# A change to a kernel

A Trainium2 kernel in raw Bass. Each change is traced through the code before it is run; then its result is given, and at the end why.

## The inputs

From the reference program:

~~~python
kernel_name = 'mk_adaln_ffn_d2_seqx_r8_1f5007'
~~~

The reference program's inputs, by name, type and shape:

~~~text
x: float32 [64, 32, 512]
cond_128: float32 [64, 128]
fside_S_0: float32 [32]
L0_cond_weight: float32 [32, 8, 9]
L0_cond_c_weight: float32 [32, 128]
L0_ffn_weight: float32 [512, 512]
L1_cond_W0: float32 [128, 128]
L1_cond_b0: float32 [128]
L1_cond_W1: float32 [128, 128]
L1_cond_b1: float32 [128]
L1_cond_W2: float32 [128, 8]
L1_cond_b2: float32 [8]
L1_cond_weight: float32 [8, 32, 32, 1]
L1_cond_bias_k: float32 [8, 32]
L1_ffn_kernel: bool [512, 512]
L1_ffn_scale: float32 []
~~~

## The kernel

This version passes the check below. Parts that the changes do not touch are left out, as marked.

~~~python
from contextlib import ExitStack
import concourse.bass as bass
from concourse import mybir
P = 128
F32 = mybir.dt.float32
F32R = mybir.dt.float32r
F16 = mybir.dt.float16
U8 = mybir.dt.uint8
ALU = mybir.AluOpType
ACT = mybir.ActivationFunctionType
AX_X = mybir.AxisListType.X
QMAX = 127.0
HALF_BIAS = 1536.0
ROUND = 1.5 * 2.0 ** 23 + 0x6600
TINY = 1.2e-38
def adaln_ffn(nc, x, cond, fside, conv_w, cond_w, ffn0_w, w0, b0, w1, b1, w2, b2, mix_w, mix_b,
              ffn1_w, ffn1_scale, out):
    B, C, L = x.shape
    D = cond.shape[1]
    _, CG, TAPS = conv_w.shape
    G = C // CG
    NK = w2.shape[1]
    NB = P // C
    NT = B // NB
    LC = L // P
    PAD = TAPS // 2
    SH = 2
    MS = (TAPS + 1) // SH
    CH = C // 2
    GH = G // 2
    NR = P // (CH * SH)
    HL = L // SH
    XW = L + 2 * PAD
    OL = P // C
    OH = C // OL
    NQ = B * C // 512
    NX = 2
    NX1 = 6
    NH = 3
    WARM = (9, 3, 4)
    assert D == P and CH * SH == C and NR == 4 and MS * SH == TAPS + 1 and NT == 16 and NQ == 4
    x_rows = x.rearrange("b c l -> (b c) l")
    out_rows = out.rearrange("b c l -> (b c) l")
    with ExitStack() as ctx:
        def sb(name, shape, dt=F32):
            return ctx.enter_context(nc.sbuf_tensor(name, shape, dt))
        def sem(name):
            return ctx.enter_context(nc.semaphore(name))
        ident = sb("ident", [P, P])
        ident_h = sb("ident_h", [P, P], F16)
        ones = sb("ones", [P, P])
        ones_r = sb("ones_r", [2, P], F32R)
        ones_h = sb("ones_h", [P, 512], F16)
        half_col = sb("half_col", [P, 1])
        table_col = sb("table_col", [P, 2])
# ... lines 56 to 58 left out
        low_high = sb("low_high", [P, 2])
        ident_p = sb("ident_p", [P, P], F16)
        conv_raw = sb("conv_raw", [C, CG, TAPS])
        conv_spread = sb("conv_spread", [C, SH, MS, G, CG, SH])
        conv_st = sb("conv_st", [P, MS, CH, SH])
        fside_row = sb("fside_row", [1, C])
        fside_rep = sb("fside_rep", [1, 2, NB, CH, SH])
        bias_col = sb("bias_col", [P, 2, NT])
        cond_raw = sb("cond_raw", [B, D])
        cond_w_raw = sb("cond_w_raw", [C, D])
        cond_T = sb("cond_T", [D, B])
        cond_wT = sb("cond_wT", [D, 2, NB, CH, SH])
        q_raw = sb("q_raw", [P, LC, L])
        q_round = sb("q_round", [P, LC, L])
        q_max = sb("q_max", [P, 3, LC])
        q_inv = sb("q_inv", [P, LC])
        wq = sb("wq", [P, LC, L], F16)
        w_scale = sb("w_scale", [P, L])
# ... lines 77 to 89 left out
        att_s = sb("att_s", [B, 4])
        att_T = sb("att_T", [NK, B])
        aggb = sb("aggb", [B, 2, C], F32R)
        aggb_row = sb("aggb_row", [2, B * C], F32R)
        aggb_bc = sb("aggb_bc", [P, NT, P])
        mix = sb("mix", [P, NT, P])
        agg_sb = sb("agg_sb", [P, OH * B])
        xs = sb("xs", [P, NX, 2, NB, XW])
        ysb = sb("ysb", [P, 4, 2, HL])
        row_max = sb("row_max", [P, 2, 2, 2])
        row_swap = sb("row_swap", [P, 2, 2, 2])
        row_both = sb("row_both", [P, 2, 2, 2])
        c_scale = sb("c_scale", [P, 2, 2, 2])
# ... lines 103 to 113 left out
        z_lo = sb("z_lo", [P, NH, L], F32R)
        res = sb("res", [P, 4, L])
        ps = ctx.enter_context(nc.psum_tensor("ps", [P, 8, 512], F32))
        Y = [ps[:, r, :] for r in range(NR)]
        TURN, ACC, Z, FIN = ps[:, 4, :], ps[:, 5, :], ps[:, 6, :], ps[:, 7, :]
        SMALL = Z
        QTURN = [ACC, TURN]
        WSC = ps[:, 2:4, 256:512]
        IDLE = FIN[:, 0:256]
        warm_set = sem("warm_set"); pads_set = sem("pads_set"); consts_set = sem("consts_set")
        ident_part = sem("ident_part"); ident_ready = sem("ident_ready"); ident_h_ready = sem("ident_h_ready")
        mask_part = sem("mask_part"); mask_ready = sem("mask_ready"); fold_ready = sem("fold_ready"); gelu_table = sem("gelu_table")
        rowm_part = sem("rowm_part"); rowm_ready = sem("rowm_ready"); low_high_ready = sem("low_high_ready")
        mix_zeroed = sem("mix_zeroed"); sign_ready = sem("sign_ready"); spread_zeroed = sem("spread_zeroed")
        cond_in = sem("cond_in"); cond_w_in = sem("cond_w_in"); conv_in = sem("conv_in"); fside_in = sem("fside_in")
        q_in = [sem(f"q_in{a}") for a in range(LC)]
        sign_in = sem("sign_in"); scale_in = sem("scale_in")
        w0_in = sem("w0_in"); b0_in = sem("b0_in"); w1_in = sem("w1_in"); b1_in = sem("b1_in")
        w2_in = sem("w2_in"); b2_in = sem("b2_in"); mixk_in = sem("mixk_in"); mixb_in = sem("mixb_in")
        cond_turned = sem("cond_turned"); cond_copied = sem("cond_copied")
        spread_ready = sem("spread_ready"); conv_turned = sem("conv_turned"); conv_copied = sem("conv_copied")
        ctx_ready = sem("ctx_ready"); fside_copied = sem("fside_copied"); bias_copied = sem("bias_copied")
        h_mm = sem("h_mm"); h_ready = sem("h_ready")
        logits_mm = sem("logits_mm"); soft_step = sem("soft_step"); exp_ready = sem("exp_ready")
        att_ready = sem("att_ready"); att_turned = sem("att_turned"); att_copied = sem("att_copied")
        aggb_mm = sem("aggb_mm"); aggb_hi = sem("aggb_hi"); aggb_lo = sem("aggb_lo"); aggb_rows = sem("aggb_rows")
        agg_mm = sem("agg_mm"); agg_copied = sem("agg_copied"); agg_in = sem("agg_in"); agg_spread = sem("agg_spread"); bc_mm = sem("bc_mm"); bc_copied = sem("bc_copied")
        q_maxima = sem("q_maxima"); q_scales = sem("q_scales"); q_floored = sem("q_floored")
        q_inverted = sem("q_inverted"); q_rounded = sem("q_rounded"); q_turned = sem("q_turned")
        wq_ready = sem("wq_ready"); wsc_mm = sem("wsc_mm"); wsc_ready = sem("wsc_ready")
        x_in = [[[sem(f"x_in{s}{q}{h}") for h in range(2)] for q in range(2)] for s in range(NX)]
        xr_in = [sem(f"xr_in{s}") for s in range(4)]
        stored = [sem(f"stored{s}") for s in range(4)]
        conv_done = sem("conv_done"); y_ready = sem("y_ready"); max_done = sem("max_done")
# ... lines 148 to 153 left out
        res_ready = sem("res_ready")
        def need(eng, s, value):
            if value > 0:
                eng.wait_ge(s, value)
        def slot(t):
            return t // 4 % NX
        def mix_block(b, ol):
            return mix[C * b:C * (b + 1), :, C * b + ol:C * (b + 1):OL]
        def agg_block(b, ol, src=FIN):
            return src[C * ol:C * (ol + 1), :].rearrange("p (o t b) -> p b t o", o=OH, b=NB)[:, b]
        def load_shift(eng, t, s):
            q, h = t // 2 % 2, t % 2
            eng.dma_start(xs[64 * h + s:64 * (h + 1):SH, slot(t), q, :, PAD - s:PAD - s + L],
                          x[NB * t:NB * (t + 1)].rearrange("b c l -> c b l")).then_inc(x_in[slot(t)][q][h], 16)
        block = ctx.enter_context(nc.Block())
        @block.sync
        def _(sp):
            def load_x(t, s):
                need(sp, conv_done, t // 2 - 2 * NX + 1)
                load_shift(sp, t, s)
            def load_rows(t):
                need(sp, x1_ready, t - 3)
                sp.dma_start(xr[:, t % 4, :], x_rows[P * t:P * (t + 1), :]).then_inc(xr_in[t % 4], 16)
            def store(t):
                sp.wait_ge(res_ready, t + 1)
                sp.dma_start(out_rows[P * t:P * (t + 1), :], res[:, t % 4, :]).then_inc(stored[t % 4], 16)
            sp.wait_ge(pads_set, 2)
            load_x(0, 0)
            load_x(0, 1)
            for a in range(LC):
                if a == 2:
                    sp.wait_ge(x_in[0][0][0], 32)
                sp.dma_start(q_raw[:, a, :], ffn0_w[P * a:P * (a + 1), :]).then_inc(q_in[a], 16)
            sp.wait_ge(q_in[0], 16)
            load_x(2, 0)
            sp.wait_ge(q_in[1], 16)
            load_x(2, 1)
            sp.wait_ge(q_in[2], 16)
            load_x(3, 0)
            sp.wait_ge(q_in[3], 16)
            load_x(3, 1)
            sp.wait_ge(x_in[0][1][0], 32)
            load_rows(0)
            sp.dma_start(sign_raw[:], ffn1_w.rearrange("(a p) f -> p a f", p=P)).then_inc(sign_in, 16)
            sp.wait_ge(x_in[0][1][1], 32)
            load_rows(1)
            sp.dma_start(scale_col[:], ffn1_scale.partition_broadcast(P)).then_inc(scale_in, 16)
            sp.wait_ge(xr_in[0], 16)
            load_x(4, 0)
            sp.wait_ge(sign_in, 16)
            load_x(4, 1)
            sp.wait_ge(xr_in[1], 16)
            load_x(5, 0)
            load_x(5, 1)
            sp.wait_ge(x_in[1][0][0], 32)
            load_rows(2)
            load_rows(3)
            sp.wait_ge(x_in[1][0][1], 32)
            load_x(6, 0)
            sp.wait_ge(xr_in[2], 16)
            load_x(6, 1)
            sp.wait_ge(xr_in[3], 16)
            load_x(7, 0)
            load_x(7, 1)
            for t in range(4, NT + 5):
                if t + 4 < NT:
                    load_x(t + 4, 0)
                    load_x(t + 4, 1)
                if t < NT:
                    load_rows(t)
                if 0 <= t - 5 < NT:
                    store(t - 5)
            for s in range(4):
                sp.wait_ge(stored[s], 16 * (NT // 4))
        @block.tensor
        def _(pe):
            def warm(n, out):
                for _ in range(n):
                    pe.matmul(out, ones_h[:, 0:P], ones_h[:, 0:out.shape[-1]], start=True, stop=True)
            def hidden1():
                pe.wait_ge(w0_in, 16)
                pe.matmul(SMALL[:, 0:B], w0_sb[:], cond_T[:, 0:B], start=True, stop=True).then_inc(h_mm, 1)
            def hidden2():
                pe.wait_ge(h_ready, 1)
                pe.wait_ge(w1_in, 16)
                pe.matmul(SMALL[:, B:2 * B], w1_sb[:], hid[:, 0, :], start=True, stop=True).then_inc(h_mm, 1)
            def logits():
                pe.wait_ge(h_ready, 2)
                pe.wait_ge(w2_in, 16)
                pe.matmul(SMALL[0:B, 2 * B:2 * B + NK], hid[:, 1, :], w2_sb[:], start=True, stop=True)\
                  .then_inc(logits_mm, 1)
            def ffn0_weights(a):
                pe.wait_ge(q_rounded, a + 1)
                need(pe, wq_ready, a - 1)
                for ih in range(2):
                    for p in range(2):
                        first = 4 * P * ih + 2 * p
                        mm = pe.transpose(QTURN[a % 2].bitcast(F16)[:, P * (2 * ih + p):P * (2 * ih + p + 1)],
                                          q_round[:, a, :].bitcast(F16)[:, first:first + 4 * P - 3:4], ident_h[:])
                mm.then_inc(q_turned, 1)
            def ffn0_scales():
                pe.wait_ge(q_scales, 2)
                for a in range(LC):
                    mm = pe.matmul(WSC[:, a // 2, P * (a % 2):P * (a % 2 + 1)],
                                   q_max[:, 1, a:a + 1].to_broadcast([P, P]), ident[:],
                                   start=True, stop=True)
                mm.then_inc(wsc_mm, 1)
            def attention():
                pe.wait_ge(att_ready, 1)
                pe.transpose(SMALL[0:NK, 3 * B:4 * B], att[:, 2, :], ident[0:B, 0:B]).then_inc(att_turned, 1)
            def mixing_weights():
                pe.wait_ge(att_copied, 1)
                pe.wait_ge(mixk_in, 16)
                pe.wait_ge(mixb_in, 16)
                pe.matmul(SMALL[0:B, 4 * B:4 * B + C], att_T[:], mixb[:], start=True, stop=True).then_inc(aggb_mm, 1)
                for h in range(OH):
                    mm = pe.matmul(FIN[:, B * h:B * (h + 1)],
                                   mixk[:, OL * h:OL * (h + 1), :].rearrange("k o c -> k (o c)"), att_T[:],
                                   start=True, stop=True)
                mm.then_inc(agg_mm, 1)
            def spread_bias(n, last_turn):
                pe.wait_ge(aggb_rows, 32)
                pe.wait_ge(consts_set, 3)
                if n == 0:
                    pe.wait_ge(agg_copied, 2)
                else:
                    pe.wait_ge(xq_ready, last_turn + 1)
                pe.matmul(FIN if n == 0 else TURN, ones_r[:], aggb_row[:, 512 * n:512 * (n + 1)], start=True, stop=True).then_inc(bc_mm, 1)
            def conv_inputs(n, qs):
                for q in qs:
                    for h in range(2):
                        pe.wait_ge(x_in[n % NX][q][h], 32 * (n // NX + 1))
                need(pe, y_ready, 2 * (4 * n + 2 * qs[0]))
            def conv_step(n, qs, m):
                for r in range(NR):
                    for j in range(NB):
                        mm = pe.matmul(Y[r][C * j:C * (j + 1), HL * qs[0]:HL * (qs[-1] + 1)],
                                       conv_st[C * r:C * (r + 1), m].rearrange("k o p -> k (o p)"),
                                       xs[C * r:C * (r + 1), n % NX, qs[0]:qs[-1] + 1, j, SH * m:SH * m + L - 1:SH],
                                       start=(m == 0), stop=(m == MS - 1), tile_position=(C * r, C * j))
                return mm
            def conv(n, qs):
                conv_inputs(n, qs)
                for m in range(MS):
                    mm = conv_step(n, qs, m)
                mm.then_inc(conv_done, 1)
            def turn_tile(t):
                pe.wait_ge(quant_done, t + 1)
                need(pe, xq_ready, t)
                if t in (4, 5, 6):
                    pe.wait_ge(bc_copied, t - 2)
                for g in range(2):
                    for ih in range(2):
                        first = 2 * P * ih
                        turned = TURN[:, 2 * P * ih:2 * P * (ih + 1)].rearrange("i (p j g o) -> i g p j o", p=SH, j=NB, g=2)
                        mm = pe.matmul(turned[:, g], rounded[:, t % 4, g, :].bitcast(F16)[:, first:first + 2 * P:2],
                                       ident_p[:], start=True, stop=True)
                mm.then_inc(turn_done, 1)
            def ffn0_tile(t):
                pe.wait_ge(xq_ready, t + 1)
                need(pe, delta_ready, t)
                for c in range(LC):
                    mm = pe.matmul(ACC, xq[:, t % 2, P * c:P * (c + 1)], wq[:, c, :], start=(c == 0), stop=(c == LC - 1))
                mm.then_inc(ffn0_done, 1)
            def mix_tile(t):
                pe.wait_ge(x1_ready, t + 1)
                need(pe, z_ready, t)
                for c in range(LC):
                    mm = pe.matmul(Z[:, P * c:P * (c + 1)], x1[:, t % NX1, P * c:P * (c + 1)], mix[:, t, :],
                                   start=True, stop=True)
                mm.then_inc(mix_done, 1)
            def ffn1_tile(t):
                pe.wait_ge(hi_ready, t + 1)
                need(pe, res_ready, t)
                for c in range(LC):
                    pe.matmul(FIN, z_hi[:, t % NH, P * c:P * (c + 1)], sign[:, c, :], start=(c == 0), stop=False)
                pe.wait_ge(lo_ready, t + 1)
                for c in range(LC):
                    mm = pe.matmul(FIN, z_lo[:, t % NH, P * c:P * (c + 1)], sign[:, c, :], start=False,
                                   stop=(c == LC - 1))
                mm.then_inc(ffn1_done, 1)
            pe.wait_ge(warm_set, 1)
            warm(WARM[0], ACC)
            pe.wait_ge(fold_ready, 1)
            pe.wait_ge(spread_ready, SH * SH)
            for p in range(SH):
                for m in range(MS):
                    at = CH * (MS * p + m)
                    mm = pe.matmul(FIN[0:2 * C, at:at + CH], conv_spread[:, p, m].rearrange("o g c s -> o (g c s)"), fold[:],
                                   start=True, stop=True)
            mm.then_inc(conv_turned, 1)
            pe.wait_ge(ident_ready, 1)
            pe.wait_ge(cond_in, 16)
            pe.wait_ge(cond_w_in, 16)
            pe.transpose(TURN[:, 0:B], cond_raw[:], ident[0:B, 0:B])
            pe.transpose(TURN[:, B:B + C], cond_w_raw[:], ident[0:C, 0:C]).then_inc(cond_turned, 1)
            warm(WARM[1], ACC)
            pe.wait_ge(conv_copied, 2)
            conv_inputs(0, [0])
            conv_step(0, [0], 0)
            pe.wait_ge(cond_copied, 3)
            hidden1()
            conv_step(0, [0], 1)
            pe.wait_ge(fside_copied, 2)
            for g in range(2):
                at = 256 + B * g
                pe.matmul(FIN[:, at:at + B],
                          cond_wT[:, g].rearrange("d j o p -> d (j o p)"),
                          cond_T[:], start=True, stop=False)
                mm = pe.matmul(FIN[:, at:at + B],
                               fside_rep[:, g].rearrange("a j o p -> a (j o p)"),
                               ones[0:1, 0:B], start=False, stop=True)
            mm.then_inc(ctx_ready, 1)
            conv_step(0, [0], 2)
            conv_step(0, [0], 3)
            hidden2()
            conv_step(0, [0], 4).then_inc(conv_done, 1)
            pe.wait_ge(ident_h_ready, 2)
            pe.wait_ge(bias_copied, 1)
            ffn0_weights(0)
            logits()
            warm(WARM[2], IDLE)
            ffn0_weights(1)
            warm(WARM[2], IDLE)
            ffn0_weights(2)
            warm(WARM[2], IDLE)
            pe.wait_ge(y_ready, 4)
            ffn0_scales()
            ffn0_weights(3)
            attention()
            conv_inputs(0, [1])
            pe.wait_ge(wsc_ready, 1)
            conv_step(0, [1], 0)
            mixing_weights()
            conv_step(0, [1], 1)
            conv_step(0, [1], 2)
            pe.wait_ge(wq_ready, LC)
            turn_tile(0)
            conv_step(0, [1], 3)
            conv_step(0, [1], 4).then_inc(conv_done, 1)
            ffn0_tile(0)
            turn_tile(1)
            ffn0_tile(1)
            pe.wait_ge(agg_copied, 2)
            pe.wait_ge(agg_spread, 2 * NB)
            spread_bias(0, 1)
            mix_tile(0)
            pe.wait_ge(bc_copied, 1)
            pe.wait_ge(sign_ready, 1)
            for t in range(4, NT + 5):
                if t % 2 == 0 and t < NT:
# ... lines 405 to 416 left out
        def _(dve):
# ... lines 418 to 420 left out
            dve.memset(conv_spread[:].rearrange("o p m g c s -> o (p m g c s)"), 0.0).then_inc(spread_zeroed, 1)
            dve.memset(ones[:], 1.0).then_inc(consts_set, 1)
            dve.memset(ones_r[:].bitcast(F32), 1.0).then_inc(consts_set, 1)
            dve.memset(half_col[:], -HALF_BIAS).then_inc(consts_set, 1)
            def conv_weights():
                dve.wait_ge(ident_ready, 1)
                dve.tensor_tensor(fold[:], ident[0:C, 0:CH], ident[0:C, CH:C], ALU.add).then_inc(fold_ready, 1)
                dve.wait_ge(mask_ready, 1)
                dve.wait_ge(conv_in, 16)
                dve.wait_ge(spread_zeroed, 1)
                for p in range(SH):
# ... lines 432 to 439 left out
            def conv_copy():
                dve.wait_ge(conv_turned, 1)
                for h in range(2):
                    dve.tensor_copy(conv_st[64 * h:64 * (h + 1)],
                                    FIN[0:2 * C, 0:SH * MS * CH].rearrange("k (p m o) -> k m o p", p=SH, m=MS))\
                       .then_inc(conv_copied, 1)
            def conv_bias():
                dve.wait_ge(ctx_ready, 1)
                for j in range(NB):
                    rows = slice(C * j, C * (j + 1))
                    last = dve.tensor_copy(bias_col[rows], FIN[rows, 256:256 + 2 * B].rearrange("r (g t j) -> r j g t", g=2, j=NB)[:, j])
                last.then_inc(bias_copied, 1)
            def ffn0_maximum(a):
                dve.wait_ge(q_in[a], 16)
                dve.tensor_reduce(q_max[:, 0, a:a + 1], q_raw[:, a, :], AX_X, ALU.max, apply_absolute_value=True)\
                   .then_inc(q_maxima, 1)
            def ffn0_inverses(h):
                a = slice(2 * h, 2 * h + 2)
                dve.wait_ge(q_maxima, 2 * h + 2)
                dve.tensor_scalar(q_max[:, 2, a], q_max[:, 0, a], 1.0 / QMAX, TINY, ALU.mult, ALU.max).then_inc(q_floored, 1)
                dve.tensor_scalar(q_max[:, 1, a], q_max[:, 0, a], 1.0 / QMAX, None, ALU.mult).then_inc(q_scales, 1)
                dve.wait_ge(q_floored, h + 1)
                dve.reciprocal(q_inv[:, a], q_max[:, 2, a]).then_inc(q_inverted, 1)
            def ffn0_scales():
                dve.wait_ge(wsc_mm, 1)
                dve.tensor_copy(w_scale[:].rearrange("p (h f) -> p h f", h=2), WSC).then_inc(wsc_ready, 1)
            def softmax_first():
                dve.wait_ge(logits_mm, 1)
                dve.wait_ge(b2_in, 16)
                dve.tensor_tensor(att[:, 0, :], SMALL[0:B, 2 * B:2 * B + NK], b2_rows[:], ALU.add).then_inc(soft_step, 1)
                dve.wait_ge(soft_step, 1)
                dve.tensor_reduce(att_s[:, 0:1], att[:, 0, :], AX_X, ALU.max).then_inc(soft_step, 1)
                dve.wait_ge(soft_step, 2)
                dve.tensor_scalar(att_s[:, 1:2], att_s[:, 0:1], -1.0, None, ALU.mult).then_inc(soft_step, 1)
            def softmax_second():
                dve.wait_ge(exp_ready, 1)
                dve.reciprocal(att_s[:, 3:4], att_s[:, 2:3]).then_inc(soft_step, 1)
                dve.wait_ge(soft_step, 4)
                dve.tensor_scalar(att[:, 2, :], att[:, 1, :], att_s[:, 3:4], None, ALU.mult).then_inc(att_ready, 1)
            def attention_copy():
                dve.wait_ge(att_turned, 1)
                dve.tensor_copy(att_T[:], SMALL[0:NK, 3 * B:4 * B]).then_inc(att_copied, 1)
            def mixed_bias():
                dve.wait_ge(aggb_mm, 1)
                dve.tensor_copy(aggb[:, 0, :], SMALL[0:B, 4 * B:4 * B + C]).then_inc(aggb_hi, 1)
                dve.wait_ge(aggb_hi, 1)
                dve.tensor_tensor(aggb[:, 1, :], SMALL[0:B, 4 * B:4 * B + C], aggb[:, 0, :].bitcast(F32), ALU.subtract)\
                   .then_inc(aggb_lo, 1)
            def mixing_weights():
                dve.wait_ge(mix_zeroed, 1)
                dve.wait_ge(agg_mm, 1)
                for b in range(NB):
                    last = dve.tensor_copy(mix_block(b, OL - 1), agg_block(b, OL - 1))
                last.then_inc(agg_copied, 1)
            def maxima(t):
                q, h = t // 2 % 2, t % 2
                dve.wait_ge(y_ready, 2 * t + 2)
                need(dve, quant_done, t - 3)
                dve.tensor_reduce(row_max[:, q, h, :], ysb[:, t % 4], AX_X, ALU.max, apply_absolute_value=True)\
                   .then_inc(max_done, 1)
            def scales(t, n):
                q, hs = t // 2 % 2, slice(t % 2, t % 2 + n)
                flat = lambda a: a[:, q, hs, :].rearrange("r h g -> r (h g)")
                done = t + n
                dve.wait_ge(max_done, done)
                dve.stream_shuffle(flat(row_swap), flat(row_max), [i ^ 1 for i in range(32)]).then_inc(swap_done, n)
                dve.wait_ge(swap_done, done)
                dve.scalar_tensor_tensor(out=flat(row_both), in0=flat(row_max), scalar=QMAX * TINY, in1=flat(row_swap),
                                         op0=ALU.max, op1=ALU.max).then_inc(both_done, n)
                dve.wait_ge(both_done, done)
                dve.tensor_scalar(flat(c_scale), flat(row_both), 1.0 / QMAX, None, ALU.mult).then_inc(cscale_done, n)
                dve.wait_ge(cscale_done, done)
                dve.reciprocal(flat(c_inv), flat(c_scale)).then_inc(cinv_done, n)
                dve.stream_shuffle(flat(n_scale), flat(c_scale), [2 * (i % 16) for i in range(32)]).then_inc(nscale_done, n)
                dve.wait_ge(nscale_done, done)
                dve.tensor_scalar(n_high[:, q, hs], n_scale[:, q, hs, 1], low_high[:, 1:2], None, ALU.mult)\
                   .then_inc(nhigh_done, n)
                dve.wait_ge(nhigh_done, done)
                dve.scalar_tensor_tensor(out=a_scale[:, t:t + n], in0=n_scale[:, q, hs, 0], scalar=low_high[:, 0:1],
                                         in1=n_high[:, q, hs], op0=ALU.mult, op1=ALU.add).then_inc(ascale_done, n)
            def dequantise(t):
                dve.wait_ge(ffn0_done, t + 1)
                dve.wait_ge(ascale_done, t + 1)
                need(dve, x1_ready, t - 1)
                dve.scalar_tensor_tensor(out=delta[:, t % 2, :], in0=ACC, scalar=a_scale[:, t:t + 1],
                                         in1=w_scale[:], op0=ALU.mult, op1=ALU.mult).then_inc(delta_ready, 1)
            def mix_bias(t):
                dve.wait_ge(mix_done, t + 1)
                dve.wait_ge(bc_copied, t // 4 + 1)
                need(dve, hi_ready, t - 1)
                need(dve, lo_ready, t - 1)
                dve.tensor_tensor(z[:, t % 2, :].rearrange("p (c r) -> p c r", c=LC),
                                  Z.rearrange("p (c r) -> p c r", c=LC),
                                  aggb_bc[:, t:t + 1, :].to_broadcast([P, LC, P]), ALU.add).then_inc(z_ready, 1)
            def result(t):
                dve.wait_ge(ffn1_done, t + 1)
                need(dve, stored[t % 4], 16 * (t // 4))
                dve.scalar_tensor_tensor(out=res[:, t % 4, :], in0=FIN, scalar=scale_col[:, 0:1],
                                         in1=x1[:, t % NX1, :], op0=ALU.mult, op1=ALU.add).then_inc(res_ready, 1)
            conv_weights()
            conv_copy()
            dve.wait_ge(cond_turned, 1)
            dve.tensor_copy(cond_T[:], TURN[:, 0:B]).then_inc(cond_copied, 1)
            for g in range(2):
                own = TURN[:, B + CH * g:B + CH * (g + 1)]
                dve.tensor_copy(cond_wT[:, g],
                                own.unsqueeze(1).unsqueeze(3).to_broadcast([D, NB, CH, SH])).then_inc(cond_copied, 1)
            dve.wait_ge(fside_in, 16)
            for g in range(2):
                own = fside_row[:, CH * g:CH * (g + 1)]
                dve.tensor_copy(fside_rep[:, g], own.unsqueeze(1).unsqueeze(3).to_broadcast([1, NB, CH, SH])).then_inc(fside_copied, 1)
            conv_bias()
            dve.wait_ge(rowm_ready, 1)
            dve.tensor_reduce(low_high[:], row_mask[:].rearrange("r (k h) -> r h k", h=2), AX_X, ALU.add)\
               .then_inc(low_high_ready, 1)
            dve.wait_ge(low_high_ready, 1)
            ffn0_maximum(0)
            ffn0_maximum(1)
            ffn0_inverses(0)
            ffn0_maximum(2)
            ffn0_maximum(3)
            ffn0_inverses(1)
            softmax_first()
            maxima(0)
            maxima(1)
            ffn0_scales()
            scales(0, 2)
            softmax_second()
            attention_copy()
            mixed_bias()
            mixing_weights()
            maxima(2)
            maxima(3)
            scales(2, 2)
            dequantise(0)
# ... lines 575 to 585 left out
                if t % 2 == 0 and t < NT:
                    maxima(t + 1)
                if 2 <= t - 2 < NT:
                    dequantise(t - 2)
        @block.scalar
        def _(act):
            act.dma_start(conv_raw[:], conv_w).then_inc(conv_in, 16)
            act.wait_ge(pads_set, 2)
            load_shift(act, 1, 0)
            load_shift(act, 1, 1)
            act.dma_start(cond_raw[:], cond).then_inc(cond_in, 16)
            act.dma_start(cond_w_raw[:], cond_w).then_inc(cond_w_in, 16)
            act.dma_start(w0_sb[:], w0).then_inc(w0_in, 16)
            act.dma_start(b0_col[:], b0.rearrange("(c a) -> c a", a=1)).then_inc(b0_in, 16)
            act.dma_start(w1_sb[:], w1).then_inc(w1_in, 16)
            act.dma_start(b1_col[:], b1.rearrange("(c a) -> c a", a=1)).then_inc(b1_in, 16)
            act.wait_ge(consts_set, 3)
            act.activation(table_col[:, 0:1], half_col[:], ACT.Gelu).then_inc(gelu_table, 1)
            def hidden(n, bias_in, bias):
                act.wait_ge(h_mm, n + 1)
                act.wait_ge(bias_in, 16)
                act.activation(hid[:, n, :], SMALL[:, B * n:B * (n + 1)], ACT.Gelu, bias=bias).then_inc(h_ready, 1)
            def ffn0_weights(a):
                act.wait_ge(q_turned, a + 1)
                act.activation(wq[:, :, P * a:P * (a + 1)],
                               QTURN[a % 2].bitcast(F16)[:, 0:L].rearrange("p (c f) -> p c f", c=LC),
                               ACT.Identity, bias=half_col[:, 0:1]).then_inc(wq_ready, 1)
            def exponentials():
                act.wait_ge(soft_step, 3)
                act.activation(att[:, 1, :], att[:, 0, :], ACT.Exp, bias=att_s[:, 1:2],
                               accum_out=att_s[:, 2:3]).then_inc(exp_ready, 1)
            def mixing_weights():
                act.wait_ge(mix_zeroed, 1)
                act.wait_ge(agg_mm, 1)
                act.activation(agg_sb[0:2 * C], FIN[0:2 * C], ACT.Copy).then_inc(agg_in, 1)
                for b in range(NB):
                    last = act.activation(mix_block(b, OL - 2), agg_block(b, OL - 2), ACT.Copy)
                last.then_inc(agg_copied, 1)
            def spread_bias(n):
                act.wait_ge(bc_mm, n + 1)
                act.activation(aggb_bc[:, 4 * n:4 * (n + 1), :].rearrange("p t r -> p (t r)"), FIN if n == 0 else TURN, ACT.Copy)\
                   .then_inc(bc_copied, 1)
            def convolved(t, g):
                act.wait_ge(conv_done, t // 2 + 1)
                act.wait_ge(bias_copied, 1)
                need(act, quant_done, t - 3)
                act.activation(ysb[:, t % 4, g, :], Y[2 * (t % 2) + g][:, HL * (t // 2 % 2):HL * (t // 2 % 2 + 1)],
                               ACT.Identity, bias=bias_col[:, g, t:t + 1]).then_inc(y_ready, 1)
            def quantised(t):
                act.wait_ge(turn_done, t + 1)
                need(act, ffn0_done, t - 1)
                act.activation(xq[:, t % 2, :], TURN, ACT.Identity, bias=half_col[:, 0:1])\
                   .then_inc(xq_ready, 1)
            def high_part(t):
                act.wait_ge(z_ready, t + 1)
                need(act, ffn1_done, t - NH + 1)
                act.activation(z_hi[:, t % NH, :], z[:, t % 2, :], ACT.Copy).then_inc(hi_ready, 1)
            hidden(0, b0_in, b0_col[:, 0:1])
            hidden(1, b1_in, b1_col[:, 0:1])
            convolved(0, 0)
            convolved(0, 1)
            ffn0_weights(0)
            convolved(1, 0)
            convolved(1, 1)
            ffn0_weights(1)
            ffn0_weights(2)
            exponentials()
            ffn0_weights(3)
            quantised(0)
            mixing_weights()
            quantised(1)
            convolved(2, 0)
            convolved(2, 1)
            convolved(3, 0)
            convolved(3, 1)
            spread_bias(0)
# ... lines 662 to 678 left out
        def _(pool):
            nc.gpsimd.memset(ident[:], 0.0).then_inc(ident_part, 1)
            pool.wait_ge(ident_part, 1)
            nc.gpsimd.affine_select(out=ident[:], in_=ident[:], compare_op=ALU.not_equal, fill=1.0, base=0,
                                    pattern=[[-1, P]], channel_multiplier=1).then_inc(ident_ready, 1)
            nc.gpsimd.memset(group_mask[:], 1.0).then_inc(mask_part, 1)
            pool.wait_ge(mask_part, 1)
            nc.gpsimd.affine_select(out=group_mask[:], in_=group_mask[:], compare_op=ALU.is_ge, fill=0.0, base=0,
                                    pattern=[[-CG, G]], channel_multiplier=1).then_inc(mask_part, 1)
# ... lines 688 to 704 left out
            nc.gpsimd.affine_select(out=row_mask[:], in_=row_mask[:], compare_op=ALU.is_ge, fill=0.0,
                                    base=CH - 1, pattern=[[CH, 2 * NR]], channel_multiplier=-1).then_inc(rowm_ready, 1)
            nc.gpsimd.memset(mix[:], 0.0).then_inc(mix_zeroed, 1)
            for a in range(LC):
                pool.wait_ge(q_inverted, a // 2 + 1)
                nc.gpsimd.tensor_scalar(q_round[:, a, :], q_raw[:, a, :], q_inv[:, a:a + 1], ROUND, ALU.mult, ALU.add)\
                  .then_inc(q_rounded, 1)
            def quantise(t):
                q, h = t // 2 % 2, t % 2
                pool.wait_ge(cinv_done, t + 1)
                pool.wait_ge(y_ready, 2 * t + 2)
                need(pool, turn_done, t - 3)
                for g in range(2):
                    last = nc.gpsimd.tensor_scalar(rounded[:, t % 4, g, :], ysb[:, t % 4, g, :], c_inv[:, q, h, g:g + 1], ROUND,
                                                   ALU.mult, ALU.add)
                last.then_inc(quant_done, 1)
            def first_sum(t):
                pool.wait_ge(delta_ready, t + 1)
                pool.wait_ge(xr_in[t % 4], 16 * (t // 4 + 1))
                need(pool, res_ready, t - NX1 + 1)
                nc.gpsimd.tensor_tensor(x1[:, t % NX1, :], xr[:, t % 4, :], delta[:, t % 2, :], ALU.add)\
                  .then_inc(x1_ready, 1)
            def low_part(t):
                pool.wait_ge(hi_ready, t + 1)
                need(pool, ffn1_done, t - NH + 1)
                nc.gpsimd.tensor_tensor(z_lo[:, t % NH, :], z[:, t % 2, :], z_hi[:, t % NH, :].bitcast(F32), ALU.subtract)\
                  .then_inc(lo_ready, 1)
            quantise(0)
            quantise(1)
            pool.wait_ge(mix_zeroed, 1)
            pool.wait_ge(agg_in, 1)
            pool.wait_ge(quant_done, 2)
            for ol in range(OL - 2):
                for b in range(NB):
                    need(pool, agg_spread, NB * ol + b)
                    nc.gpsimd.tensor_copy(mix_block(b, ol), agg_block(b, ol, agg_sb)).then_inc(agg_spread, 1)
            pool.wait_ge(agg_spread, 2 * NB)
            pool.wait_ge(aggb_lo, 1)
            for h in range(2):
                pool.dma_start(aggb_row[h:h + 1, :].bitcast(F32).rearrange("a (b o) -> a b o", b=B),
                               aggb[:, h, :].bitcast(F32)).then_inc(aggb_rows, 16)
            pool.wait_ge(sign_in, 16)
            nc.gpsimd.tensor_scalar(sign[:], sign_raw[:], 2.0, -1.0, ALU.mult, ALU.add).then_inc(sign_ready, 1)
            quantise(2)
            quantise(3)
# ... lines 750 to 759 left out
_INS = ['x', 'cond_128', 'fside_S_0', 'L0_cond_weight', 'L0_cond_c_weight', 'L0_ffn_weight', 'L1_cond_W0',
        'L1_cond_b0', 'L1_cond_W1', 'L1_cond_b1', 'L1_cond_W2', 'L1_cond_b2', 'L1_cond_weight',
        'L1_cond_bias_k', 'L1_ffn_kernel', 'L1_ffn_scale']
def kernel(**inputs):
# ... lines 764 to 769 left out
    for name in _INS:
# ... lines 771 to 776 left out
        args.append(nc.dram_tensor(f"in_{name}_dram", a.shape, _mybir.dt.from_np(a.dtype), kind="ExternalInput").ap())
    out = nc.dram_tensor("out_0_dram", arrays["in_x_dram"].shape, _mybir.dt.float32, kind="ExternalOutput").ap()
# ... lines 779 to 782 left out
~~~

## The check

Each version is built for the chip and then run in the instruction-level simulator with its race detector on. The run must end, and the outputs must be finite and agree with the reference within bounds. A version can fail by a data race, a semaphore race, a deadlock, NaN or inf, wrong values, a read of memory that it has not written, or a refusal by the build. The simulator fills memory that was never written with NaN and refuses most reads of bytes that still belong to an earlier tile. The race detector takes semaphore waits and drains, with what follows from them, as order. Queue order serves between TensorE's matmuls and transposes, except in the row-tile case below; on another engine it does not order a compute instruction's write after an earlier compute instruction's read, whatever the distance. It also counts as data races, when nothing orders them, two engines on one PSUM bank and 32-partition quadrant, reads included; two matmuls from different row tiles of one tiling mode into one bank and quadrant; and two Pool instructions in which different Q7 cores both read or both write the same 16 partitions, the cores being counted from each operand's start partition. A wait on an engine's compute instruction covers its earlier compute instructions. Most reads of SBUF or PSUM bytes last written under another tensor's name are refused, padding included.

## Change 1, to the kernel above

~~~diff
--- before.py
+++ after.py
@@ -37,7 +37,7 @@
     NX = 2
     NX1 = 6
     NH = 3
-    WARM = (9, 3, 4)
+    WARM = (9, 9, 3, 6)
     assert D == P and CH * SH == C and NR == 4 and MS * SH == TAPS + 1 and NT == 16 and NQ == 4
     x_rows = x.rearrange("b c l -> (b c) l")
     out_rows = out.rearrange("b c l -> (b c) l")
@@ -62,12 +62,12 @@
         conv_spread = sb("conv_spread", [C, SH, MS, G, CG, SH])
         conv_st = sb("conv_st", [P, MS, CH, SH])
         fside_row = sb("fside_row", [1, C])
-        fside_rep = sb("fside_rep", [1, 2, NB, CH, SH])
+        fside_rep = sb("fside_rep", [1, C, SH])
         bias_col = sb("bias_col", [P, 2, NT])
         cond_raw = sb("cond_raw", [B, D])
         cond_w_raw = sb("cond_w_raw", [C, D])
         cond_T = sb("cond_T", [D, B])
-        cond_wT = sb("cond_wT", [D, 2, NB, CH, SH])
+        cond_wT = sb("cond_wT", [D, C, SH])
         q_raw = sb("q_raw", [P, LC, L])
         q_round = sb("q_round", [P, LC, L])
         q_max = sb("q_max", [P, 3, LC])
@@ -93,7 +93,7 @@
         aggb_row = sb("aggb_row", [2, B * C], F32R)
         aggb_bc = sb("aggb_bc", [P, NT, P])
         mix = sb("mix", [P, NT, P])
-        agg_sb = sb("agg_sb", [P, OH * B])
+        agg_sb = sb("agg_sb", [C, OH * B])
         xs = sb("xs", [P, NX, 2, NB, XW])
         ysb = sb("ysb", [P, 4, 2, HL])
         row_max = sb("row_max", [P, 2, 2, 2])
@@ -117,9 +117,8 @@
         Y = [ps[:, r, :] for r in range(NR)]
         TURN, ACC, Z, FIN = ps[:, 4, :], ps[:, 5, :], ps[:, 6, :], ps[:, 7, :]
         SMALL = Z
-        QTURN = [ACC, TURN]
+        QTURN = [ACC, TURN, FIN, ACC]
         WSC = ps[:, 2:4, 256:512]
-        IDLE = FIN[:, 0:256]
         warm_set = sem("warm_set"); pads_set = sem("pads_set"); consts_set = sem("consts_set")
         ident_part = sem("ident_part"); ident_ready = sem("ident_ready"); ident_h_ready = sem("ident_h_ready")
         mask_part = sem("mask_part"); mask_ready = sem("mask_ready"); fold_ready = sem("fold_ready"); gelu_table = sem("gelu_table")
@@ -134,7 +133,7 @@
         spread_ready = sem("spread_ready"); conv_turned = sem("conv_turned"); conv_copied = sem("conv_copied")
         ctx_ready = sem("ctx_ready"); fside_copied = sem("fside_copied"); bias_copied = sem("bias_copied")
         h_mm = sem("h_mm"); h_ready = sem("h_ready")
-        logits_mm = sem("logits_mm"); soft_step = sem("soft_step"); exp_ready = sem("exp_ready")
+        logits_mm = sem("logits_mm"); soft_step = sem("soft_step"); exp_ready = sem("exp_ready"); exp_table = sem("exp_table")
         att_ready = sem("att_ready"); att_turned = sem("att_turned"); att_copied = sem("att_copied")
         aggb_mm = sem("aggb_mm"); aggb_hi = sem("aggb_hi"); aggb_lo = sem("aggb_lo"); aggb_rows = sem("aggb_rows")
         agg_mm = sem("agg_mm"); agg_copied = sem("agg_copied"); agg_in = sem("agg_in"); agg_spread = sem("agg_spread"); bc_mm = sem("bc_mm"); bc_copied = sem("bc_copied")
@@ -177,12 +176,15 @@
             def store(t):
                 sp.wait_ge(res_ready, t + 1)
                 sp.dma_start(out_rows[P * t:P * (t + 1), :], res[:, t % 4, :]).then_inc(stored[t % 4], 16)
+            sp.dma_start(conv_raw[:], conv_w).then_inc(conv_in, 16)
             sp.wait_ge(pads_set, 2)
             load_x(0, 0)
             load_x(0, 1)
             for a in range(LC):
+                if a == 1:
+                    sp.wait_ge(x_in[0][0][0], 32)
                 if a == 2:
-                    sp.wait_ge(x_in[0][0][0], 32)
+                    sp.wait_ge(x_in[0][0][1], 32)
                 sp.dma_start(q_raw[:, a, :], ffn0_w[P * a:P * (a + 1), :]).then_inc(q_in[a], 16)
             sp.wait_ge(q_in[0], 16)
             load_x(2, 0)
@@ -244,11 +246,11 @@
                   .then_inc(logits_mm, 1)
             def ffn0_weights(a):
                 pe.wait_ge(q_rounded, a + 1)
-                need(pe, wq_ready, a - 1)
+                need(pe, wq_ready, a - 2)
                 for ih in range(2):
                     for p in range(2):
                         first = 4 * P * ih + 2 * p
-                        mm = pe.transpose(QTURN[a % 2].bitcast(F16)[:, P * (2 * ih + p):P * (2 * ih + p + 1)],
+                        mm = pe.transpose(QTURN[a].bitcast(F16)[:, P * (2 * ih + p):P * (2 * ih + p + 1)],
                                           q_round[:, a, :].bitcast(F16)[:, first:first + 4 * P - 3:4], ident_h[:])
                 mm.then_inc(q_turned, 1)
             def ffn0_scales():
@@ -351,51 +353,58 @@
             pe.wait_ge(conv_copied, 2)
             conv_inputs(0, [0])
             conv_step(0, [0], 0)
-            pe.wait_ge(cond_copied, 3)
+            pe.wait_ge(cond_copied, 2)
             hidden1()
             conv_step(0, [0], 1)
-            pe.wait_ge(fside_copied, 2)
+            pe.wait_ge(fside_copied, 1)
             for g in range(2):
-                at = 256 + B * g
-                pe.matmul(FIN[:, at:at + B],
-                          cond_wT[:, g].rearrange("d j o p -> d (j o p)"),
-                          cond_T[:], start=True, stop=False)
-                mm = pe.matmul(FIN[:, at:at + B],
-                               fside_rep[:, g].rearrange("a j o p -> a (j o p)"),
-                               ones[0:1, 0:B], start=False, stop=True)
+                for j in range(NB):
+                    pe.matmul(FIN[C * j:C * (j + 1), 256 + NT * g:256 + NT * (g + 1)],
+                              cond_wT[:, CH * g:CH * (g + 1)].rearrange("d o p -> d (o p)"),
+                              cond_T[:, j:B:NB], start=True, stop=False, tile_position=(0, C * j))
+                for j in range(NB):
+                    mm = pe.matmul(FIN[C * j:C * (j + 1), 256 + NT * g:256 + NT * (g + 1)],
+                                   fside_rep[:, CH * g:CH * (g + 1)].rearrange("a o p -> a (o p)"),
+                                   ones[0:1, 0:NT], start=False, stop=True, tile_position=(0, C * j))
             mm.then_inc(ctx_ready, 1)
             conv_step(0, [0], 2)
+            hidden2()
             conv_step(0, [0], 3)
-            hidden2()
             conv_step(0, [0], 4).then_inc(conv_done, 1)
+            logits()
             pe.wait_ge(ident_h_ready, 2)
+            warm(WARM[2], ACC)
+            ffn0_weights(0)
+            warm(WARM[2], TURN)
+            ffn0_weights(1)
             pe.wait_ge(bias_copied, 1)
-            ffn0_weights(0)
-            logits()
-            warm(WARM[2], IDLE)
-            ffn0_weights(1)
-            warm(WARM[2], IDLE)
+            warm(WARM[2], FIN)
             ffn0_weights(2)
-            warm(WARM[2], IDLE)
+            pe.wait_ge(wq_ready, 1)
+            warm(WARM[2], ACC)
+            ffn0_weights(3)
+            pe.wait_ge(wq_ready, 2)
+            warm(WARM[2], TURN)
+            attention()
             pe.wait_ge(y_ready, 4)
             ffn0_scales()
-            ffn0_weights(3)
-            attention()
+            pe.wait_ge(wq_ready, 3)
+            warm(WARM[2], TURN)
+            mixing_weights()
+            warm(WARM[3], TURN)
+            pe.wait_ge(wsc_ready, 1)
             conv_inputs(0, [1])
-            pe.wait_ge(wsc_ready, 1)
-            conv_step(0, [1], 0)
-            mixing_weights()
-            conv_step(0, [1], 1)
-            conv_step(0, [1], 2)
+            for m in range(MS - 2):
+                conv_step(0, [1], m)
             pe.wait_ge(wq_ready, LC)
             turn_tile(0)
-            conv_step(0, [1], 3)
-            conv_step(0, [1], 4).then_inc(conv_done, 1)
+            conv_step(0, [1], MS - 2)
+            conv_step(0, [1], MS - 1).then_inc(conv_done, 1)
             ffn0_tile(0)
             turn_tile(1)
             ffn0_tile(1)
             pe.wait_ge(agg_copied, 2)
-            pe.wait_ge(agg_spread, 2 * NB)
+            pe.wait_ge(agg_spread, NB)
             spread_bias(0, 1)
             mix_tile(0)
             pe.wait_ge(bc_copied, 1)
@@ -445,10 +454,7 @@
                        .then_inc(conv_copied, 1)
             def conv_bias():
                 dve.wait_ge(ctx_ready, 1)
-                for j in range(NB):
-                    rows = slice(C * j, C * (j + 1))
-                    last = dve.tensor_copy(bias_col[rows], FIN[rows, 256:256 + 2 * B].rearrange("r (g t j) -> r j g t", g=2, j=NB)[:, j])
-                last.then_inc(bias_copied, 1)
+                dve.tensor_copy(bias_col[:], FIN[:, 256:256 + 2 * NT].rearrange("r (g t) -> r g t", g=2)).then_inc(bias_copied, 1)
             def ffn0_maximum(a):
                 dve.wait_ge(q_in[a], 16)
                 dve.tensor_reduce(q_max[:, 0, a:a + 1], q_raw[:, a, :], AX_X, ALU.max, apply_absolute_value=True)\
@@ -489,7 +495,9 @@
                 dve.wait_ge(mix_zeroed, 1)
                 dve.wait_ge(agg_mm, 1)
                 for b in range(NB):
-                    last = dve.tensor_copy(mix_block(b, OL - 1), agg_block(b, OL - 1))
+                    dve.tensor_copy(mix_block(b, OL - 1), agg_block(b, OL - 1))
+                for b in range(NB // 2):
+                    last = dve.tensor_copy(mix_block(b, OL - 2), agg_block(b, OL - 2))
                 last.then_inc(agg_copied, 1)
             def maxima(t):
                 q, h = t // 2 % 2, t % 2
@@ -540,15 +548,9 @@
             conv_copy()
             dve.wait_ge(cond_turned, 1)
             dve.tensor_copy(cond_T[:], TURN[:, 0:B]).then_inc(cond_copied, 1)
-            for g in range(2):
-                own = TURN[:, B + CH * g:B + CH * (g + 1)]
-                dve.tensor_copy(cond_wT[:, g],
-                                own.unsqueeze(1).unsqueeze(3).to_broadcast([D, NB, CH, SH])).then_inc(cond_copied, 1)
+            dve.tensor_copy(cond_wT[:], TURN[:, B:B + C].unsqueeze(2).to_broadcast([D, C, SH])).then_inc(cond_copied, 1)
             dve.wait_ge(fside_in, 16)
-            for g in range(2):
-                own = fside_row[:, CH * g:CH * (g + 1)]
-                dve.tensor_copy(fside_rep[:, g], own.unsqueeze(1).unsqueeze(3).to_broadcast([1, NB, CH, SH])).then_inc(fside_copied, 1)
-            conv_bias()
+            dve.tensor_copy(fside_rep[:], fside_row[:].unsqueeze(2).to_broadcast([1, C, SH])).then_inc(fside_copied, 1)
             dve.wait_ge(rowm_ready, 1)
             dve.tensor_reduce(low_high[:], row_mask[:].rearrange("r (k h) -> r h k", h=2), AX_X, ALU.add)\
                .then_inc(low_high_ready, 1)
@@ -556,16 +558,17 @@
             ffn0_maximum(0)
             ffn0_maximum(1)
             ffn0_inverses(0)
+            conv_bias()
             ffn0_maximum(2)
             ffn0_maximum(3)
             ffn0_inverses(1)
             softmax_first()
             maxima(0)
+            softmax_second()
             maxima(1)
+            attention_copy()
+            scales(0, 2)
             ffn0_scales()
-            scales(0, 2)
-            softmax_second()
-            attention_copy()
             mixed_bias()
             mixing_weights()
             maxima(2)
@@ -589,12 +592,11 @@
                     dequantise(t - 2)
         @block.scalar
         def _(act):
-            act.dma_start(conv_raw[:], conv_w).then_inc(conv_in, 16)
+            act.dma_start(cond_raw[:], cond).then_inc(cond_in, 16)
+            act.dma_start(cond_w_raw[:], cond_w).then_inc(cond_w_in, 16)
             act.wait_ge(pads_set, 2)
             load_shift(act, 1, 0)
             load_shift(act, 1, 1)
-            act.dma_start(cond_raw[:], cond).then_inc(cond_in, 16)
-            act.dma_start(cond_w_raw[:], cond_w).then_inc(cond_w_in, 16)
             act.dma_start(w0_sb[:], w0).then_inc(w0_in, 16)
             act.dma_start(b0_col[:], b0.rearrange("(c a) -> c a", a=1)).then_inc(b0_in, 16)
             act.dma_start(w1_sb[:], w1).then_inc(w1_in, 16)
@@ -608,7 +610,7 @@
             def ffn0_weights(a):
                 act.wait_ge(q_turned, a + 1)
                 act.activation(wq[:, :, P * a:P * (a + 1)],
-                               QTURN[a % 2].bitcast(F16)[:, 0:L].rearrange("p (c f) -> p c f", c=LC),
+                               QTURN[a].bitcast(F16)[:, 0:L].rearrange("p (c f) -> p c f", c=LC),
                                ACT.Identity, bias=half_col[:, 0:1]).then_inc(wq_ready, 1)
             def exponentials():
                 act.wait_ge(soft_step, 3)
@@ -617,8 +619,10 @@
             def mixing_weights():
                 act.wait_ge(mix_zeroed, 1)
                 act.wait_ge(agg_mm, 1)
-                act.activation(agg_sb[0:2 * C], FIN[0:2 * C], ACT.Copy).then_inc(agg_in, 1)
+                act.activation(agg_sb[:], FIN[0:C], ACT.Copy).then_inc(agg_in, 1)
                 for b in range(NB):
+                    act.activation(mix_block(b, 1), agg_block(b, 1), ACT.Copy)
+                for b in range(NB // 2, NB):
                     last = act.activation(mix_block(b, OL - 2), agg_block(b, OL - 2), ACT.Copy)
                 last.then_inc(agg_copied, 1)
             def spread_bias(n):
@@ -642,17 +646,18 @@
                 act.activation(z_hi[:, t % NH, :], z[:, t % 2, :], ACT.Copy).then_inc(hi_ready, 1)
             hidden(0, b0_in, b0_col[:, 0:1])
             hidden(1, b1_in, b1_col[:, 0:1])
+            act.activation(table_col[:, 1:2], half_col[:], ACT.Exp).then_inc(exp_table, 1)
             convolved(0, 0)
             convolved(0, 1)
-            ffn0_weights(0)
+            exponentials()
             convolved(1, 0)
             convolved(1, 1)
+            ffn0_weights(0)
             ffn0_weights(1)
             ffn0_weights(2)
-            exponentials()
             ffn0_weights(3)
+            mixing_weights()
             quantised(0)
-            mixing_weights()
             quantised(1)
             convolved(2, 0)
             convolved(2, 1)
@@ -734,11 +739,10 @@
             pool.wait_ge(mix_zeroed, 1)
             pool.wait_ge(agg_in, 1)
             pool.wait_ge(quant_done, 2)
-            for ol in range(OL - 2):
-                for b in range(NB):
-                    need(pool, agg_spread, NB * ol + b)
-                    nc.gpsimd.tensor_copy(mix_block(b, ol), agg_block(b, ol, agg_sb)).then_inc(agg_spread, 1)
-            pool.wait_ge(agg_spread, 2 * NB)
+            for b in range(NB):
+                need(pool, agg_spread, b)
+                nc.gpsimd.tensor_copy(mix_block(b, 0), agg_block(b, 0, agg_sb)).then_inc(agg_spread, 1)
+            pool.wait_ge(agg_spread, NB)
             pool.wait_ge(aggb_lo, 1)
             for h in range(2):
                 pool.dma_start(aggb_row[h:h + 1, :].bitcast(F32).rearrange("a (b o) -> a b o", b=B),
~~~

### Trace

1. The diff, hunk by hunk.
- `WARM` gains a fourth count.
- `fside_rep` becomes [1, C, SH], `cond_wT` [D, C, SH].
- `agg_sb` shrinks to [C, OH*B].
- `QTURN` becomes [ACC, TURN, FIN, ACC], banks 5, 4, 7, 5; `IDLE` goes.
- New semaphore `exp_table`.
- SP issues the `conv_raw` load and waits on `x_in[0][0][0]`, `x_in[0][0][1]` before `q_raw` loads 1 and 2.
- PE `ffn0_weights`: `need(pe, wq_ready, a - 2)`, `QTURN[a]`.
- PE main: `cond_copied` 2, `fside_copied` 1, column-tiled bias matmuls, warm-ups into ACC, TURN, FIN, reordered calls, `agg_spread` NB.
- DVE `conv_bias`: one copy.
- DVE `mixing_weights`: also copies blocks (b, OL-2) for b = 0, 1.
- DVE: one copy each for `cond_wT`, `fside_rep`; `conv_bias`, `softmax_second`, `attention_copy`, `ffn0_scales` move.
- ACT: DMAs reordered; `QTURN[a]`; `mixing_weights` copies `FIN[0:C]`, blocks (b, 1), blocks (2..3, OL-2); an Exp into `table_col[:, 1:2]`; calls reordered.
- Pool copies only ol = 0.

2. Sizes. `NR = P // (CH * SH)` = 4 with CH*SH = C gives C = 32, NB = 4, OL = 4, OH = 8, CH = 16. NT = 16 gives B = 64. `OH * B` = 512 columns, one whole bank. `conv_step` runs m = 0..4, so MS = 5.

3. Do the copy counts still match? DVE increments `cond_copied` twice (`cond_T`, `cond_wT`) and `fside_copied` once. PE waits for 2 and 1. They agree. `conv_in` is still waited on by `dve.wait_ge(conv_in, 16)`; the rest of `conv_weights` is left out. The SP wait on `x_in[0][0][1]` needs ACT's two `load_shift(act, 1, s)` DMAs, which wait only on `pads_set`, whose producer is left out.

4. Bias matmuls. For g = 0, j = 0..3 the output is partitions 32j..32j+31, columns 256..271; g = 1 uses 272..287. `cond_wT[:, CH*g:CH*(g+1)]` flattens to 16*2 = 32 columns, and `cond_T[:, j:B:NB]` has 16 columns, batches 4t+j. The old copy picked column (g, t, j) for rows j, the same batch. Each quadrant holds one group: `start=True`, then the `fside_rep` matmul adds, before g = 1 clears the bits. Both operands start at partition 0, row tile 0, and the column tile equals the output's start partition. DVE's earlier read of FIN in `conv_copy` is closed by `pe.wait_ge(conv_copied, 2)`. `conv_bias` reads exactly 256..287 on 128 partitions, all written.

5. Warm-ups and transposes by bank.
- ACC before a = 0: only PE has touched it.
- TURN before a = 1: DVE's reads of `TURN[:, 0:B+C]` are closed by `cond_copied` 2.
- FIN before a = 2: `pe.wait_ge(bias_copied, 1)` stands directly before.
- ACC before a = 3: `pe.wait_ge(wq_ready, 1)` covers ACT's read for a = 0.
- TURN afterwards: `pe.wait_ge(wq_ready, 2)` covers a = 1.
- `mixing_weights` writes FIN after `pe.wait_ge(wq_ready, 3)`, covering a = 2.
- `ffn0_tile(0)` writes ACC after `pe.wait_ge(wq_ready, LC)`.
Each warm-up directly before an `ffn0_weights` call precedes its transposes on the PE queue, and the Trainium skill, page "PSUM — Partial Sum Buffer", states that matmuls start and complete in program order, so none of these warm-ups lands on the data of the transposes that follow it.

6. Is there a cycle? PE: conv steps, `logits`, weights 0..3, `attention`, `ffn0_scales`, `mixing_weights`. `q_rounded` 3 needs `q_inverted` 2, which DVE gives after `conv_bias` (`ctx_ready`, early on PE). ACT `exponentials` needs `soft_step` 3 from `softmax_first`, which needs only `logits_mm`. DVE `maxima(0)` needs `y_ready` 2, `softmax_second` needs `exp_ready`, `maxima(1)` needs `y_ready` 4; ACT gives these in that order before `ffn0_weights(0)`. PE's `wq_ready` 1 and 2 then arrive, `attention` finds `att_ready`, DVE runs `attention_copy`, `scales(0, 2)`, then `ffn0_scales` on `wsc_mm`. ACT's `mixing_weights` needs `agg_mm`, which PE gives before `turn_tile(0)`. `soft_step` still counts 1, 2, 3, then 4. Every wait is met.

7. SMALL (bank 6) and WSC (banks 2, 3). `hidden2` waits `h_ready` 1, `logits` waits `h_ready` 2. `attention` waits `att_ready`, after DVE's read of the logits. PE `mixing_weights` waits `att_copied`. WSC is written after `y_ready` 4, and the q = 1 convolution follows `wsc_ready`. These all close.

8. Who reads FIN after `agg_mm`? `agg_block(b, ol)` is `src[C * ol:C * (ol + 1), :]` with `src=FIN`, so ol is the 32-partition quadrant of bank 7. Before the change DVE read quadrant 3 only, and ACT read quadrants 0, 1 and 2. After it:
- DVE: ol = 3 for b = 0..3, then `agg_block(b, OL - 2)` for b = 0, 1, partitions 64..95.
- ACT: `FIN[0:C]`, ol = 1 for b = 0..3, then `agg_block(b, OL - 2)` for b = 2, 3, partitions 64..95.
Both engines now read bank 7, quadrant 2, at different columns.

9. Does anything order those two sets of reads? DVE's function waits on `mix_zeroed` and `agg_mm`; ACT's waits on the same two. Before it, DVE waits on `wsc_mm` and `aggb_mm` (PE) and on `y_ready` 4, which ACT gives before its `mixing_weights`. No earlier DVE wait follows from ACT's copies; the next ACT-fed wait, `y_ready` 6 in `maxima(2)`, comes after DVE's copies. In the other direction, ACT's last waits are `q_turned` 4 and `agg_mm`. `agg_mm` follows `att_copied`, which DVE gives before its FIN reads. `agg_copied` is waited on only by PE. The Trainium skill, page "PSUM — Partial Sum Buffer", states that a ScalarE read and a VectorE read of one bank and quadrant collide even at disjoint columns, and the check counts reads too. The pair is unordered on every schedule: a data race.

10. Remaining places. Coverage of `mix`: Pool ol = 0, ACT ol = 1, ol = 2 shared between the two engines by b, DVE ol = 3; all 16 blocks are written once. `agg_sb` [32, 512] matches `FIN[0:C]`, and Pool reads it after `agg_in`. `agg_spread` reaches 4 = NB, matching both waits, and `need(pool, agg_spread, b)` chains the Pool copies. `agg_copied` gets one increment from each engine's last copy, total 2. The new Exp reads `half_col` after `act.wait_ge(consts_set, 3)` and writes column 1 of `table_col`, apart from the Gelu's column 0. `exp_table` has no printed wait. Parts of `kernel` and of the steady loops are left out.

11. Weighing. Counts, shapes, values and the wait graph close in steps 3 to 7 and 10, so neither a refusal nor a hang is shown ahead of the mixing-weight copies. Step 9 leaves DVE and ACT both reading bank 7, partitions 64..95, with no semaphore path in either direction, whatever the timing. The forecast is that the run will fail first there with a PSUM bank conflict, reported as a data race.

Verdict before the run: it fails with a data race (chance of passing: 4 in 100).

### Result

The version failed with a data race.

~~~text
PsumBankConflict: PSUM bank conflict (core 0): Activation READ(ps) and the earlier DVE READ(ps) both use PSUM bank 7, partitions 64-95, and nothing orders them: the earlier instruction is DVE instruction #53 and engine Activation is only synchronized with DVE instructions through #37.
Prior Instruction I-1560 : DVE TensorCopy out=[dt.float32@mix_set+65570:[[2048, 32], [128, 16], [4, 8]]] in=[dt.float32@ps_set+265729:[[4096, 32], [4, 16], [64, 8]]]  update:S[agg_copied]++1
Current Instruction I-1924 : ACT Activation out=[dt.float32@mix_set+131138:[[2048, 32], [128, 16], [4, 8]]] in=[dt.float32@ps_set+265730:[[4096, 32], [4, 16], [64, 8]], 0, 1, 0] func=ActivationFunctionType.Copy 
~~~

## Trying a fix

Steps 8 and 9 found it: DVE #53 is the `OL - 2` copy for b = 1, the Activation read is b = 2's, both in bank 7, partitions 64-95. Each quadrant needs one reader; giving DVE all of `OL - 2` adds no wait and keeps Pool relieved.

~~~diff
--- before.py
+++ after.py
@@ -497,5 +497,5 @@
                 for b in range(NB):
                     dve.tensor_copy(mix_block(b, OL - 1), agg_block(b, OL - 1))
-                for b in range(NB // 2):
+                for b in range(NB):
                     last = dve.tensor_copy(mix_block(b, OL - 2), agg_block(b, OL - 2))
                 last.then_inc(agg_copied, 1)
@@ -622,7 +622,5 @@
                 act.activation(agg_sb[:], FIN[0:C], ACT.Copy).then_inc(agg_in, 1)
                 for b in range(NB):
-                    act.activation(mix_block(b, 1), agg_block(b, 1), ACT.Copy)
-                for b in range(NB // 2, NB):
-                    last = act.activation(mix_block(b, OL - 2), agg_block(b, OL - 2), ACT.Copy)
+                    last = act.activation(mix_block(b, 1), agg_block(b, 1), ACT.Copy)
                 last.then_inc(agg_copied, 1)
             def spread_bias(n):
~~~

DVE now reads only quadrants 2 and 3 of `FIN`, ACT only 0 and 1, so no bank and quadrant is shared. All 16 blocks of `mix` are still written once, and `agg_copied` still reaches 2 from each engine's last copy, which closes `FIN` for `spread_bias`. No wait is added, so no cycle arises. The remaining risk is a later fault that the stopped run hid, in the reordered calls or left-out steady loops; none shows in the printed lines. Chance of passing: 90 in 100.

The patched version passed the check.

The pass confirms that the two copy sets were the only fault the check met; the patched version was not run on a chip. It cures the fault and gives up the split of `OL - 2`. "Each quadrant needs one reader" is too strict, since a semaphore would also do. "DVE now reads only quadrants 2 and 3 of `FIN`" holds for these copies alone, and so does "ACT only 0 and 1": DVE's `conv_bias` and ACT's `ffn0_weights(2)` each read all 128 partitions of `FIN`, ordered by waits through PE.

## Why change 1 failed

The rule, applied by the message and stated by the Trainium skill, page "PSUM — Partial Sum Buffer": two engines must not access one bank and quadrant unordered, reads and disjoint columns included. In the original kernel DVE read quadrant 3 and ACT quadrants 0 to 2, which protected these copies. On a chip both engines are released by `agg_mm`, so the reads can overlap; that page reports `PSUM_COLLISION` and wrong read data for such a pair (not run).

The trace in hindsight. Steps 8 and 9 decided it, and both hold. One clause is false: step 6 says that `softmax_first` needs only `logits_mm`, but the code also has `dve.wait_ge(b2_in, 16)`, whose load is not printed; the verdict does not rest on it. Steps 3 and 10 rested partly on left-out lines (`conv_weights`, the producer of `pads_set`, the steady loops, any wait on `exp_table`); the patched version differs from the failing one only in the two `mixing_weights` functions, which settles those doubts for the check, not for the chip. No second fault showed.

To carry over. When PSUM accesses are redistributed between engines, list the bank and 32-partition quadrant of every read and write per engine. Two engines that share one quadrant of a bank, even at disjoint columns, need semaphore order between their accesses, direct or through a third engine; splitting by quadrant needs none for the bank rule.
